# A change to a kernel

A Trainium2 kernel in raw Bass. Each change is traced through the code before it is run; then its result is given, and at the end why.

## The kernel

This version passes the check below. Parts that the changes do not touch are left out, as marked.

~~~python
from collections import namedtuple
from contextlib import ExitStack
import concourse.bass as bass
from concourse import mybir
ALU = mybir.AluOpType
ACT = mybir.ActivationFunctionType
AX = mybir.AxisListType
F32 = mybir.dt.float32
F32R = mybir.dt.float32r
BF16 = mybir.dt.bfloat16
P = 128
BANK = 512
RING = 3
TURN_BANKS = 4
TURN_BY_ACT = (True, True, False, True)
QG = 256
LEAD = 3
FRONT = 0.7
EXP_LAG = 2
LN_EPS = 1e-5
MASKED = -2.38e38
LOWEST = -3.4e38
PRIMED = 1
MOD_MIN = 0.25
# ... lines 25 to 28 left out
    taken = [0]
    def emit(kind, g=0, h=0, r=0, j=0, c=0):
        bank = use = 0
        if kind in ("proj", "vproj", "score", "bcast", "out"):
            bank, use = taken[0] % RING, taken[0] // RING
            taken[0] += 1
        n = counts.get(kind, 0)
        counts[kind] = n + 1
        steps.append(Step(kind, g, h, r, j, c, bank, use, n))
    def finish_row():
        g, r, _ = waiting.pop(0)
        emit("exp", g=g, h=r % 2, r=r)
        if r == 3:
            emit("sum", g=g)
    def run(item):
        kind, at = item
        emit(kind, **at)
        if kind == "score" and at["c"] == chunks(at["g"]) - 1:
            waiting.append((at["g"], at["r"], len(steps)))
        while waiting and len(steps) - waiting[0][2] >= EXP_LAG:
            finish_row()
    def project(c):
        return [("proj", dict(h=h, j=j, c=c)) for j in range(2) for h in range(2)] + [("vproj", dict(c=c))]
    def scores(g):
        return [("score", dict(g=g, h=r % 2, r=r, c=c)) for r in range(4) for c in range(chunks(g))]
    def turns(g):
        out = [("turn", dict(g=g, j=0)), ("turn", dict(g=g, j=1)), ("bcast", dict(g=g)), ("pv", dict(g=g, j=0))]
        for j in range(2, 2 * g + 2):
            out += [("turn", dict(g=g, j=j)), ("pv", dict(g=g, j=j - 1))]
        out += [("pv", dict(g=g, j=2 * g + 1)), ("norm", dict(g=g))]
        if g and g % 2 == 0:
            out.insert(6, ("out", dict(c=g // 2 - 1)))
        return out
# ... lines 62 to 79 left out
def chunks(g):
    return (2 * g + 2 + 3) // 4
def adaln_block(nc, x, w_qkv, w_out, Wr, br, W1, b1, W2, b2, c_in, wmod, out):
    _, S, E = x.shape
    _, H, D3 = w_qkv.shape
    D = D3 // 3
    NE, FF, _ = W1.shape
    T = S // P
    NC = S // BANK
    TPC = BANK // P
    FT = FF // P
    PAIRS = H // 2
    GROUPS = S // QG
    Q_SCALE = float(D) ** -0.5
    assert E == P and D == 64 and Q_SCALE == 0.125 and FF == BANK
    steps, uses, counts = plan_pair(S)
    ring_tail = [PAIRS * u for u in uses]
    with ExitStack() as ctx:
        def sb(name, shape, dt=F32):
            return ctx.enter_context(nc.sbuf_tensor(name, shape, dt))
        def sem(name):
            return ctx.enter_context(nc.semaphore(name))
        x_sb = sb("x_sb", [P, T, E])
        hT = sb("hT", [P, S])
# ... lines 104 to 106 left out
        v_sb = sb("v_sb", [P, T, P])
# ... lines 108 to 110 left out
        probs = sb("probs", [P, 2, 4, S])
        pT = sb("pT", [P, TURN_BANKS, BANK])
        rinv_b = sb("rinv_b", [P, 2, QG])
        oT = sb("oT", [P, S])
        accT = sb("accT", [P, S])
# ... lines 116 to 121 left out
        ident = sb("ident", [P, P])
        ident_r = sb("ident_r", [P, P], F32R)
        ident_b = sb("ident_b", [P, P], BF16)
        causal = sb("causal", [P, P])
        causal_b = sb("causal_b", [P, P], BF16)
        w1_rows = sb("w1_rows", [P, NE * FT, E])
        w2_rows = probs[:, 1, 0:2, :].rearrange("p r s -> p (r s)").rearrange(
            "p (e f) -> p e f", e=NE)
        b1_rows = sb("b1_rows", [NE * FT, P])
        b1T = sb("b1T", [P, NE * FT])
        b2_sb = sb("b2_sb", [NE, E])
        wr_rows = sb("wr_rows", [NE, E])
        wrT = sb("wrT", [P, NE])
        br_b = sb("br_b", [P, NE])
# ... lines 136 to 141 left out
        mod = sb("mod", [P, 8])
# ... lines 143 to 160 left out
        top_no = sb("top_no", [P, T, NE])
        first_no = sb("first_no", [P, T])
        onehot = sb("onehot", [P, T, NE])
        onehotT = pT[0:NE, :, :].rearrange("p n s -> p (n s)")
        ps = ctx.enter_context(nc.psum_tensor("ps", [P, 8, BANK], F32))
        ps_ring = ps[:, 0:RING, :]
        ps_turn = ps[:, RING:RING + TURN_BANKS, :]
        ps_o = ps[:, 7, :]
        ps_five = ps[:, 0:5, :]
        ps_two = ps[:, 5:7, :]
        x_in = [sem(f"x_in{c}") for c in range(NC)]
        mod_in = sem("mod_in")
        late_in = sem("late_in")
        w2_in = sem("w2_in")
        small_turned = sem("small_turned")
        small_ready = sem("small_ready")
        ident_made = sem("ident_made")
# ... lines 178 to 192 left out
        bank_free = [sem(f"bank_free{b}") for b in range(RING)]
# ... lines 194 to 197 left out
        pT_full = sem("pT_full")
        exp_done = sem("exp_done")
        pT_taken = [sem(f"pT_taken{b}") for b in range(TURN_BANKS)]
        pv_done = sem("pv_done")
        o_ready = sem("o_ready")
# ... lines 203 to 205 left out
        w_turned = sem("w_turned")
        w_by_act = sem("w_by_act")
        w_by_dve = sem("w_by_dve")
        logits_full = sem("logits_full")
        onehot_ready = sem("onehot_ready")
        onehot_turned = sem("onehot_turned")
        onehotT_ready = sem("onehotT_ready")
        b2_full = sem("b2_full")
        b2_taken = sem("b2_taken")
        hid_full = sem("hid_full")
        hid_by_act = sem("hid_by_act")
        hid_by_dve = sem("hid_by_dve")
        y_full = sem("y_full")
        y_used = sem("y_used")
        out_ready = sem("out_ready")
        out_stored = sem("out_stored")
        x_tiles = x.rearrange("a (t p) e -> p (a t) e", p=P)
        out_tiles = out.rearrange("a (t p) e -> p (a t) e", p=P)
        w_qkv_heads = w_qkv.rearrange("e h d -> h e d")
        w_qkv_pairs = w_qkv.rearrange("e (n h) d -> n e h d", h=2)
        w_out_pairs = w_out.rearrange("(n h) d e -> n (h d) e", h=2)
        hid = [oT, accT]
        w1T = probs[:, 0, 0:2, :].rearrange("p r s -> p (r s)")
        w2T = probs[:, 0, 2:4, :].rearrange("p r s -> p (r s)").rearrange(
            "p (e f d) -> p e f d", e=NE, f=FT)
        moe = v_sb
        def width(s):
            keys = (2 * s.g + s.r // 2 + 1) * P
            return min(BANK, keys - s.c * BANK)
        block = ctx.enter_context(nc.Block())
        @block.sync
        def _(sp):
            def load_pair(pair):
                for twice in range(2):
                    for h in range(2):
                        sp.dma_start(w_qk[:, h, :, twice, :],
                                     w_qkv_heads[2 * pair + h, :, 0:2 * D].rearrange("e (j d) -> e j d", j=2)
                                     ).then_inc(w_in, 16)
                sp.dma_start(w_v[:].rearrange("e (h d) -> e h d", h=2),
                             w_qkv_pairs[pair, :, :, 2 * D:3 * D]).then_inc(w_in, 16)
            for c in range(NC):
                sp.dma_start(x_sb[:, TPC * c:TPC * c + TPC, :],
                             x_tiles[:, TPC * c:TPC * c + TPC, :]).then_inc(x_in[c], 16)
                if c == 0:
                    sp.dma_start(c_col[:], c_in.rearrange("a e -> e a")).then_inc(mod_in, 16)
                    sp.dma_start(wmod_sb, wmod).then_inc(mod_in, 16)
            load_pair(0)
            sp.dma_start(wo_pair[:], w_out_pairs[0]).then_inc(wo_in, 16)
            sp.dma_start(w1_rows[:], W1.rearrange("e (f p) d -> p (e f) d", p=P)).then_inc(late_in, 16)
            sp.dma_start(b1_rows[:], b1.rearrange("e (f p) -> (e f) p", p=P)).then_inc(late_in, 16)
            sp.dma_start(b2_sb[:], b2).then_inc(late_in, 16)
            sp.dma_start(wr_rows[:], Wr).then_inc(late_in, 16)
            sp.dma_start(br_b[:], br.rearrange("(a n) -> a n", a=1).broadcast_to([P, NE])).then_inc(late_in, 16)
            last_vproj = [s for s in steps if s.kind == "vproj"][-1]
            last_out = [s for s in steps if s.kind == "out"][-1]
            with sp.Fori(0, PAIRS - 1) as pair:
                sp.wait_ge(bank_free[last_vproj.bank], pair * uses[last_vproj.bank] + last_vproj.use + 1 + PRIMED)
                load_pair(pair + 1)
                sp.wait_ge(bank_free[last_out.bank], pair * uses[last_out.bank] + last_out.use + 1 + PRIMED)
                sp.dma_start(wo_pair[:], w_out_pairs[pair + 1]).then_inc(wo_in, 16)
            sp.wait_ge(pT_full, PAIRS * counts["turn"] + PRIMED)
            sp.dma_start(w2_rows, W2.rearrange("e d f -> d e f")).then_inc(w2_in, 16)
            for c in range(NC):
                sp.wait_ge(out_ready, c + 1)
                sp.dma_start(out_tiles[:, TPC * c:TPC * c + TPC, :],
                             moe[:, TPC * c:TPC * c + TPC, :]).then_inc(out_stored, 16)
            sp.wait_ge(out_stored, 16 * NC)
        @block.gpsimd
        def _(pool):
            nc.gpsimd.memset(ident[:], 0.0).then_inc(ident_made, 1)
            nc.gpsimd.memset(causal[:], 0.0).then_inc(ident_made, 1)
            nc.gpsimd.iota(expert_no[:], pattern=[[1, NE]], base=-NE, channel_multiplier=0,
                           allow_small_or_imprecise_dtypes=True).then_inc(ident_made, 1)
            pool.wait_ge(ident_made, 3)
            nc.gpsimd.affine_select(out=ident[:], in_=ident[:], compare_op=ALU.not_equal, fill=1.0,
                                    base=0, pattern=[[-1, P]], channel_multiplier=1).then_inc(ident_made, 1)
            nc.gpsimd.affine_select(out=causal[:], in_=causal[:], compare_op=ALU.is_ge, fill=MASKED,
                                    base=0, pattern=[[-1, P]], channel_multiplier=1).then_inc(ident_made, 1)
        @block.tensor
        def _(pe):
            for primed in (pT_full, pv_done, y_full):
                pe.sem_inc(primed, PRIMED)
            pe.wait_ge(silu_done, 1)
            for j in range(6):
                pe.matmul(ps_o[:, j:j + 1], wmod_sb[:, E * j:E * j + E], c_silu[:], start=True, stop=True)
            pe.matmul(ps_o[:, E:2 * E], c_silu[:].to_broadcast([P, P]), wmod_sb[:, 5 * E:6 * E],
                      start=True, stop=True).then_inc(mod_full, 1)
            def turn_tokens(base):
                for c in range(NC):
                    pe.wait_ge(norm_ready, base + c + 1)
                    if c >= 2:
                        pe.wait_ge(h_ready, base + c - 1)
                    for t in range(TPC):
                        m = pe.transpose(ps_two[:, c % 2, P * t:P * t + P],
                                         accT[:, (TPC * c + t) * P:(TPC * c + t + 1) * P], ident[:])
                    m.then_inc(turn_full, 1)
            pe.wait_ge(ident_made, 5)
            turn_tokens(0)
            pe.wait_ge(ident_cast, 3)
            pe.wait_ge(h_ready, NC)
            with pe.Fori(0, PAIRS) as pair:
                def free(s):
                    pe.wait_ge(bank_free[s.bank], pair * uses[s.bank] + s.use + PRIMED)
                projected = {s.c: s for s in steps if s.kind == "proj"}
                v_projected = {s.c: s for s in steps if s.kind == "vproj"}
                turns_per_bank = counts["turn"] // TURN_BANKS
                for s in steps:
# ... lines 313 to 373 left out
                    elif s.kind == "out":
                        if s.n == 0:
                            pe.wait_ge(wo_in, pair * 16 + 16)
                        pe.wait_ge(o_ready, pair * GROUPS + 2 * s.c + 2 + PRIMED)
                        free(s)
                        pe.matmul(ps_ring[:, s.bank, :], wo_pair[:], oT[:, s.c * BANK:(s.c + 1) * BANK],
                                  start=True, stop=True).then_inc(bank_full[s.bank], 1)
            pe.wait_ge(gated, 1)
            pe.wait_ge(late_in, 16 * 5)
            pe.transpose(ps_five[:, 4, 0:NE * FT], b1_rows[:], ident[0:NE * FT, 0:NE * FT])
            pe.transpose(ps_five[:, 4, NE * FT:NE * FT + NE], wr_rows[:], ident[0:NE, 0:NE]).then_inc(small_turned, 1)
            for c in range(NC):
                if c >= 2:
# ... lines 387 to 392 left out
            turn_tokens(NC)
            pe.wait_ge(h_ready, 2 * NC)
            pe.wait_ge(small_ready, 1)
            for t in range(T):
                m = pe.matmul(ps_o[:, t * NE:t * NE + NE], hT[:, t * P:t * P + P], wrT[:], start=True, stop=True)
            m.then_inc(logits_full, 1)
            pe.wait_ge(w2_in, 16)
            for n in range(2 * NE):
                if n >= 4:
                    pe.wait_ge(w_by_act if n % 2 == 0 else w_by_dve, n // 2 - 1)
                for f in range(FT):
                    e = n // 2
                    rows = w1_rows[:, e * FT + f, :] if n % 2 == 0 else w2_rows[:, e, f * P:(f + 1) * P]
                    m = pe.transpose(ps_five[:, n % 4, P * f:P * f + P], rows, ident[:])
                m.then_inc(w_turned, 1)
            pe.wait_ge(onehot_ready, 1)
            for c in range(NC):
                if c >= 2:
                    pe.wait_ge(onehotT_ready, c - 1)
                for t in range(TPC):
                    m = pe.transpose(ps_two[0:NE, c % 2, P * t:P * t + P], onehot[:, TPC * c + t, :], ident[:])
                m.then_inc(onehot_turned, 1)
            pe.wait_ge(w_by_act, NE)
            pe.wait_ge(w_by_dve, NE)
            for c in range(NC):
                pe.wait_ge(onehotT_ready, c + 1)
                for t in range(TPC):
                    i = TPC * c + t
                    m = pe.matmul(ps_five[:, c, P * t:P * t + P], onehotT[:, P * i:P * i + P], b2_sb[:],
                                  start=True, stop=True)
                m.then_inc(b2_full, 1)
            pe.wait_ge(b2_taken, NC)
            with pe.Fori(0, NC) as c:
                def hidden(e):
                    for f in range(FT):
                        taken = max(0, (e - 1) * (FT // 2) + f // 2 + 1) if e else 0
                        pe.wait_ge(hid_by_act if f % 2 == 0 else hid_by_dve, c * (NE * FT // 2) + taken + PRIMED)
                        pe.matmul(ps_five[:, f, :], w1T[:, (e * FT + f) * P:(e * FT + f + 1) * P],
                                  hT[:, bass.ds(c * BANK, BANK)], start=True, stop=True).then_inc(hid_full, 1)
                def output(e):
                    pe.wait_ge(hid_by_act, c * (NE * FT // 2) + (e + 1) * (FT // 2) + PRIMED)
                    pe.wait_ge(hid_by_dve, c * (NE * FT // 2) + (e + 1) * (FT // 2) + PRIMED)
                    pe.wait_ge(y_used, c * NE + max(0, e - 1) + PRIMED)
                    for t in range(TPC):
                        for f in range(FT):
                            m = pe.matmul(ps_two[:, e % 2, P * t:P * t + P],
                                          hid[e % 2][:, f * BANK + t * P:f * BANK + (t + 1) * P],
                                          w2T[:, e, f, :], start=(f == 0), stop=(f == FT - 1))
                    m.then_inc(y_full, 1)
                hidden(0)
                for e in range(1, NE):
                    hidden(e)
                    output(e - 1)
                output(NE - 1)
        @block.scalar
        def _(act):
            act.sem_inc(hid_by_act, PRIMED)
            act.wait_ge(mod_in, 32)
            act.activation(c_exp[:], c_col[:], ACT.Exp, scale=-1.0).then_inc(c_exp_done, 1)
            def take_h(base, scale_col, bias_col):
                act.wait_ge(var_ready, base // NC + 1)
                act.activation(std[:], var_eps[:], ACT.Sqrt).then_inc(sqrt_done, 1)
                act.wait_ge(mod_done, 1)
                for c in range(NC):
                    act.wait_ge(turn_full, base + c + 1)
                    act.activation(hT[:, c * BANK:(c + 1) * BANK], ps_two[:, c % 2, :], ACT.Identity,
                                   bias=mod[:, bias_col:bias_col + 1],
                                   scale=mod[:, scale_col:scale_col + 1]).then_inc(h_ready, 1)
            take_h(0, 6, 0)
            with act.Fori(0, PAIRS) as pair:
                def full(s):
                    act.wait_ge(bank_full[s.bank], pair * uses[s.bank] + s.use + 1)
                for s in steps:
# ... lines 466 to 485 left out
                    elif s.kind == "bcast":
                        full(s)
                        act.wait_ge(o_ready, pair * GROUPS + max(0, s.g - 1) + PRIMED)
                        act.copy(rinv_b[:, s.g % 2, :], ps_ring[:, s.bank, 0:QG]).then_inc(bank_free[s.bank], 1)
            take_h(NC, 7, 3)
            for n in range(0, 2 * NE, 2):
                act.wait_ge(w_turned, n + 1)
                act.copy(w1T[:, n // 2 * FF:(n // 2 + 1) * FF], ps_five[:, n % 4, :]).then_inc(w_by_act, 1)
            for c in range(NC):
                act.wait_ge(onehot_turned, c + 1)
                act.copy(onehotT[:, c * BANK:(c + 1) * BANK], ps_two[0:NE, c % 2, :]).then_inc(onehotT_ready, 1)
            for c in range(NC):
                act.wait_ge(b2_full, c + 1)
                act.copy(moe[:, TPC * c:TPC * c + TPC, :].rearrange("p t d -> p (t d)"),
                         ps_five[:, c, :]).then_inc(b2_taken, 1)
            act.wait_ge(small_ready, 1)
            with act.Fori(0, NC) as c:
                for e in range(NE):
                    for f in range(0, FT, 2):
                        act.wait_ge(hid_full, c * (NE * FT) + e * FT + f + 1)
                        if f == 0:
                            act.wait_ge(y_full, c * NE + max(0, e - 1) + PRIMED)
                        act.activation(hid[e % 2][:, f * BANK:(f + 1) * BANK], ps_five[:, f, :], ACT.Relu,
                                       bias=b1T[:, e * FT + f:e * FT + f + 1]).then_inc(hid_by_act, 1)
        @block.vector
        def _(dve):
            chained = [0]
            def link(ins):
                chained[0] += 1
                ins.then_inc(dve_chain, 1)
                dve.wait_ge(dve_chain, chained[0])
            for primed in [o_ready, hid_by_dve, y_used] + bank_free + pT_taken:
                dve.sem_inc(primed, PRIMED)
            dve.wait_ge(c_exp_done, 1)
            link(dve.tensor_scalar(c_den[:], c_exp[:], 1.0, None, ALU.add))
            link(dve.reciprocal(c_rec[:], c_den[:]))
            dve.tensor_tensor(c_silu[:], c_rec[:], c_col[:], ALU.mult).then_inc(silu_done, 1)
            def normalise(time):
                for c in range(NC):
                    if time == 0:
                        dve.wait_ge(x_in[c], 16)
                    for t in range(TPC * c, TPC * c + TPC):
                        m = dve.bn_stats(stats[:, t, :], x_sb[:, t, :])
                link(m)
                for t in range(T):
                    m = dve.bn_aggr(mean_var[:, t, :], stats[:, t, :])
                link(m)
                dve.tensor_scalar(var_eps[:], mean_var[:, :, 1], LN_EPS, None, ALU.add).then_inc(var_ready, 1)
                dve.wait_ge(var_ready, time + 1)
                dve.wait_ge(sqrt_done, time + 1)
                link(dve.reciprocal(rough[:], std[:]))
                link(dve.tensor_tensor(newton[:], rough[:], rough[:], ALU.mult))
                link(dve.tensor_tensor(newton[:], newton[:], var_eps[:], ALU.mult))
                link(dve.tensor_scalar(newton[:], newton[:], -0.5, 1.5, ALU.mult, ALU.add))
                link(dve.tensor_tensor(rstd[:], rough[:], newton[:], ALU.mult))
                for t in range(T):
                    m = dve.tensor_scalar(accT[:, t * P:(t + 1) * P], x_sb[:, t, :], mean_var[:, t, 0:1],
                                          rstd[:, t:t + 1], ALU.subtract, ALU.mult)
                    if t % TPC == TPC - 1:
                        m.then_inc(norm_ready, 1)
# ... lines 546 to 562 left out
                m = dve.scalar_tensor_tensor(out=gate[:], in0=sign[:], scalar=-1.0, in1=size[:],
                                             op0=ALU.add, op1=ALU.mult)
            m.then_inc(mod_done, 1)
            dve.wait_ge(ident_made, 5)
            dve.tensor_copy(ident_r[:], ident[:]).then_inc(ident_cast, 1)
            dve.tensor_copy(ident_b[:], ident[:]).then_inc(ident_cast, 1)
            dve.tensor_copy(causal_b[:], causal[:]).then_inc(ident_cast, 1)
            dve.wait_ge(turn_full, NC)
            dve.memset(accT[:], 0.0).then_inc(acc_zeroed, 1)
            dve.wait_ge(acc_zeroed, 1)
            with dve.Fori(0, PAIRS) as pair:
                def full(s):
                    dve.wait_ge(bank_full[s.bank], pair * uses[s.bank] + s.use + 1)
                for s in steps:
# ... lines 577 to 634 left out
            for c in range(NC):
                dve.wait_ge(back_full, c + 1)
                xs = x_sb[:, TPC * c:TPC * c + TPC, :].rearrange("p t d -> p (t d)")
                dve.tensor_tensor(xs, ps_two[:, c % 2, :], xs, ALU.add).then_inc(back_used, 1)
            dve.wait_ge(small_turned, 1)
            dve.tensor_copy(b1T[:], ps_five[:, 4, 0:NE * FT])
            dve.tensor_copy(wrT[:], ps_five[:, 4, NE * FT:NE * FT + NE]).then_inc(small_ready, 1)
            dve.wait_ge(back_used, NC)
            normalise(1)
            dve.wait_ge(logits_full, 1)
            dve.wait_ge(late_in, 16 * 5)
            link(dve.tensor_tensor(logits[:], ps_o[:, 0:T * NE].rearrange("p (t n) -> p t n", t=T),
                                   br_b[:].unsqueeze(1).broadcast_to([P, T, NE]), ALU.add))
            link(dve.tensor_reduce(top[:], logits[:], AX.X, ALU.max))
            link(dve.tensor_tensor(is_top[:], logits[:], top[:].unsqueeze(2).broadcast_to([P, T, NE]), ALU.is_equal))
            link(dve.tensor_tensor(top_no[:], is_top[:], expert_no[:].unsqueeze(1).broadcast_to([P, T, NE]), ALU.mult))
            link(dve.tensor_reduce(first_no[:], top_no[:], AX.X, ALU.min))
            dve.tensor_tensor(onehot[:], expert_no[:].unsqueeze(1).broadcast_to([P, T, NE]),
                              first_no[:].unsqueeze(2).broadcast_to([P, T, NE]), ALU.is_equal).then_inc(onehot_ready, 1)
            for n in range(1, 2 * NE, 2):
                dve.wait_ge(w_turned, n + 1)
                dve.tensor_copy(w2T[:, n // 2, :, :].rearrange("p f d -> p (f d)"),
                                ps_five[:, n % 4, :]).then_inc(w_by_dve, 1)
            dve.wait_ge(b2_taken, NC)
            dve.wait_ge(onehot_ready, 1)
            with dve.Fori(0, NC) as c:
                def hidden(e):
                    for f in range(1, FT, 2):
                        dve.wait_ge(hid_full, c * (NE * FT) + e * FT + f + 1)
                        if f == 1:
                            dve.wait_ge(y_full, c * NE + max(0, e - 1) + PRIMED)
                        dve.tensor_scalar(hid[e % 2][:, f * BANK:(f + 1) * BANK], ps_five[:, f, :],
                                          b1T[:, e * FT + f:e * FT + f + 1], 0.0, ALU.add,
                                          ALU.max).then_inc(hid_by_dve, 1)
                def add(e):
                    dve.wait_ge(y_full, c * NE + e + 1 + PRIMED)
                    dve.wait_ge(y_used, c * NE + e + PRIMED)
                    for t in range(TPC):
                        sum_t = moe[:, bass.ds(c * TPC + t, 1), :]
                        m = dve.scalar_tensor_tensor(
                            out=sum_t, in0=ps_two[:, e % 2, P * t:P * t + P].unsqueeze(1),
                            scalar=onehot[:, bass.ds(c * TPC + t, 1), e],
                            in1=sum_t, op0=ALU.mult, op1=ALU.add)
                    m.then_inc(y_used, 1)
                hidden(0)
                for e in range(1, NE):
                    hidden(e)
                    add(e - 1)
                add(NE - 1)
            dve.wait_ge(y_used, NC * NE + PRIMED)
            for c in range(NC):
                part = moe[:, TPC * c:TPC * c + TPC, :]
                link(dve.tensor_tensor(part, part, gate_b[:].unsqueeze(1).broadcast_to([P, TPC, E]), ALU.mult))
                dve.tensor_tensor(part, part, x_sb[:, TPC * c:TPC * c + TPC, :], ALU.add).then_inc(out_ready, 1)
_INS = ['L0_attn_x', 'L0_attn_w_qkv', 'L0_attn_w_out', 'L0_ffn_Wr', 'L0_ffn_br', 'L0_ffn_W1', 'L0_ffn_b1',
        'L0_ffn_W2', 'L0_ffn_b2', 'L0_c', 'L0_wmod']
_OUTS = [((1, 2048, 128), 'float32')]
def kernel(**inputs):
# ... lines 693 to 698 left out
    for name in _INS:
        a = _np.ascontiguousarray(inputs[name])
        arrays[f"in_{name}_dram"] = a
        args.append(nc.dram_tensor(f"in_{name}_dram", a.shape, _mybir.dt.from_np(a.dtype), kind="ExternalInput").ap())
    for i, (shape, dtype) in enumerate(_OUTS):
        dt = _mybir.dt.from_np(_np.dtype(dtype))
        args.append(nc.dram_tensor(f"out_{i}_dram", shape, dt, kind="ExternalOutput").ap())
# ... lines 706 to 710 left out
~~~

## The check

Each version is built for the chip and then run in the instruction-level simulator with its race detector on. The run must end, and the outputs must be finite and agree with the reference within bounds. A version can fail by a data race, a semaphore race, a deadlock, NaN or inf, wrong values, a read of memory that it has not written, or a refusal by the build. The simulator fills memory that was never written with NaN and refuses most reads of bytes that still belong to an earlier tile.

## Change 1, to the kernel above

~~~diff
--- before.py
+++ after.py
@@ -7,12 +7,13 @@
 AX = mybir.AxisListType
 F32 = mybir.dt.float32
 F32R = mybir.dt.float32r
+I32 = mybir.dt.int32
 BF16 = mybir.dt.bfloat16
 P = 128
 BANK = 512
 RING = 3
 TURN_BANKS = 4
-TURN_BY_ACT = (True, True, False, True)
+TURN_BY_ACT = (True, True, True, False)
 QG = 256
 LEAD = 3
 FRONT = 0.7
@@ -91,6 +92,10 @@
     PAIRS = H // 2
     GROUPS = S // QG
     Q_SCALE = float(D) ** -0.5
+    BODY = 8
+    ROUNDS = -(-(T + NE - 1) // BODY)
+    SLOTS = ROUNDS * BODY
+    EXPERT = 2 * FF + FT + E
     assert E == P and D == 64 and Q_SCALE == 0.125 and FF == BANK
     steps, uses, counts = plan_pair(S)
     ring_tail = [PAIRS * u for u in uses]
@@ -125,11 +130,13 @@
         causal = sb("causal", [P, P])
         causal_b = sb("causal_b", [P, P], BF16)
         w1_rows = sb("w1_rows", [P, NE * FT, E])
-        w2_rows = probs[:, 1, 0:2, :].rearrange("p r s -> p (r s)").rearrange(
+        after = probs[:].rearrange("p a r s -> p (a r s)")
+        experts = after[:, 0:NE * EXPERT].rearrange("p (e c) -> p e c", e=NE)
+        w2_rows = after[:, NE * EXPERT:NE * EXPERT + NE * FF].rearrange(
             "p (e f) -> p e f", e=NE)
+        chosen = after[:, NE * EXPERT:(NE + 4) * EXPERT].rearrange(
+            "p (s c) -> p s c", s=4)
         b1_rows = sb("b1_rows", [NE * FT, P])
-        b1T = sb("b1T", [P, NE * FT])
-        b2_sb = sb("b2_sb", [NE, E])
         wr_rows = sb("wr_rows", [NE, E])
         wrT = sb("wrT", [P, NE])
         br_b = sb("br_b", [P, NE])
@@ -161,7 +168,23 @@
         top_no = sb("top_no", [P, T, NE])
         first_no = sb("first_no", [P, T])
         onehot = sb("onehot", [P, T, NE])
-        onehotT = pT[0:NE, :, :].rearrange("p n s -> p (n s)")
+        PAD_T, PAD_E = T // 2, NE // 2
+        upto_t = [sb(f"upto_t{i}", [P, PAD_T + T, NE]) for i in range(2)]
+        upto_e = [sb(f"upto_e{i}", [P, PAD_E + NE]) for i in range(2)]
+        steps_of_p = sb("steps_of_p", [P, T])
+        above = sb("above", [P, NE, T])
+        slot_parts = sb("slot_parts", [P, T, NE])
+        slot_f = sb("slot_f", [P, T])
+        slot = sb("slot", [P, T], I32)
+        tile_nos = sb("tile_nos", [P, SLOTS + 1])
+        ended = sb("ended", [P, SLOTS + 1, NE])
+        expert_f = sb("expert_f", [P, SLOTS + 1])
+        tile_expert = sb("tile_expert", [P, SLOTS + 1], I32)
+        earlier = sb("earlier", [P, P])
+        ones = sb("ones", [P, P])
+        zeros = sb("zeros", [P, P])
+        x_sorted = nc.dram_tensor("x_sorted", [(SLOTS + 4) * P, E], F32).ap()
+        y_sorted = nc.dram_tensor("y_sorted", [SLOTS * P, E], F32).ap()
         ps = ctx.enter_context(nc.psum_tensor("ps", [P, 8, BANK], F32))
         ps_ring = ps[:, 0:RING, :]
         ps_turn = ps[:, RING:RING + TURN_BANKS, :]
@@ -208,15 +231,22 @@
         w_by_dve = sem("w_by_dve")
         logits_full = sem("logits_full")
         onehot_ready = sem("onehot_ready")
-        onehot_turned = sem("onehot_turned")
-        onehotT_ready = sem("onehotT_ready")
-        b2_full = sem("b2_full")
-        b2_taken = sem("b2_taken")
+        sort_full = sem("sort_full")
+        slots_ready = sem("slots_ready")
+        chosen_known = sem("chosen_known")
+        scattered = sem("scattered")
+        zero_made = sem("zero_made")
+        zero_stored = sem("zero_stored")
+        tile_read = [sem(f"tile_read{k}") for k in range(4)]
+        tile_turned = sem("tile_turned")
+        tile_h_ready = sem("tile_h_ready")
+        expert_copied = sem("expert_copied")
         hid_full = sem("hid_full")
-        hid_by_act = sem("hid_by_act")
-        hid_by_dve = sem("hid_by_dve")
+        hid_ready = sem("hid_ready")
         y_full = sem("y_full")
-        y_used = sem("y_used")
+        y_taken = sem("y_taken")
+        y_stored = [sem(f"y_stored{k}") for k in range(4)]
+        gathered = [sem(f"gathered{c}") for c in range(NC)]
         out_ready = sem("out_ready")
         out_stored = sem("out_stored")
         x_tiles = x.rearrange("a (t p) e -> p (a t) e", p=P)
@@ -224,11 +254,13 @@
         w_qkv_heads = w_qkv.rearrange("e h d -> h e d")
         w_qkv_pairs = w_qkv.rearrange("e (n h) d -> n e h d", h=2)
         w_out_pairs = w_out.rearrange("(n h) d e -> n (h d) e", h=2)
-        hid = [oT, accT]
-        w1T = probs[:, 0, 0:2, :].rearrange("p r s -> p (r s)")
-        w2T = probs[:, 0, 2:4, :].rearrange("p r s -> p (r s)").rearrange(
-            "p (e f d) -> p e f d", e=NE, f=FT)
-        moe = v_sb
+        tile_in = v_sb[:, 0:4, :]
+        tile_hT = v_sb[:, 4:6, :]
+        tile_y = v_sb[:, 8:12, :]
+        hidT = oT[:].rearrange("p (s f n) -> p s f n", s=4, f=FT)
+        y_back = accT[:].rearrange("p (t d) -> p t d", t=T)
+        x_sorted_tiles = x_sorted.rearrange("(i p) d -> i p d", p=P)
+        y_sorted_tiles = y_sorted.rearrange("(i p) d -> i p d", p=P)
         def width(s):
             keys = (2 * s.g + s.r // 2 + 1) * P
             return min(BANK, keys - s.c * BANK)
@@ -253,8 +285,10 @@
             sp.dma_start(wo_pair[:], w_out_pairs[0]).then_inc(wo_in, 16)
             sp.dma_start(w1_rows[:], W1.rearrange("e (f p) d -> p (e f) d", p=P)).then_inc(late_in, 16)
             sp.dma_start(b1_rows[:], b1.rearrange("e (f p) -> (e f) p", p=P)).then_inc(late_in, 16)
-            sp.dma_start(b2_sb[:], b2).then_inc(late_in, 16)
             sp.dma_start(wr_rows[:], Wr).then_inc(late_in, 16)
+            sp.wait_ge(zero_made, 1)
+            sp.dma_start(x_sorted.rearrange("(i p) d -> p i d", p=P),
+                         zeros[:].unsqueeze(1).broadcast_to([P, SLOTS + 4, E])).then_inc(zero_stored, 16)
             sp.dma_start(br_b[:], br.rearrange("(a n) -> a n", a=1).broadcast_to([P, NE])).then_inc(late_in, 16)
             last_vproj = [s for s in steps if s.kind == "vproj"][-1]
             last_out = [s for s in steps if s.kind == "out"][-1]
@@ -265,10 +299,24 @@
                 sp.dma_start(wo_pair[:], w_out_pairs[pair + 1]).then_inc(wo_in, 16)
             sp.wait_ge(pT_full, PAIRS * counts["turn"] + PRIMED)
             sp.dma_start(w2_rows, W2.rearrange("e d f -> d e f")).then_inc(w2_in, 16)
+            sp.dma_start(experts[:, :, 2 * FF + FT:EXPERT],
+                         b2.rearrange("(a e) d -> a e d", a=1).broadcast_to([P, NE, E])).then_inc(w2_in, 16)
+            sp.wait_ge(scattered, 16 * T)
+            for k in range(4):
+                sp.dma_start(tile_in[:, k, :], x_sorted_tiles[k]).then_inc(tile_read[k], 16)
+            with sp.Fori(0, ROUNDS) as rnd:
+                for k in range(BODY):
+                    sp.wait_ge(tile_turned, rnd * BODY + k + 1)
+                    sp.dma_start(tile_in[:, k % 4, :],
+                                 x_sorted_tiles[rnd * BODY + k + 4]).then_inc(tile_read[k % 4], 16)
+                    sp.wait_ge(y_taken, rnd * BODY + k + 1 + PRIMED)
+                    sp.dma_start(y_sorted_tiles[rnd * BODY + k], tile_y[:, k % 4, :]).then_inc(y_stored[k % 4], 16)
             for c in range(NC):
                 sp.wait_ge(out_ready, c + 1)
                 sp.dma_start(out_tiles[:, TPC * c:TPC * c + TPC, :],
-                             moe[:, TPC * c:TPC * c + TPC, :]).then_inc(out_stored, 16)
+                             y_back[:, TPC * c:TPC * c + TPC, :]).then_inc(out_stored, 16)
+            for k in range(4):
+                sp.wait_ge(tile_read[k], 16 * (SLOTS // 4 + 1))
             sp.wait_ge(out_stored, 16 * NC)
         @block.gpsimd
         def _(pool):
@@ -276,14 +324,33 @@
             nc.gpsimd.memset(causal[:], 0.0).then_inc(ident_made, 1)
             nc.gpsimd.iota(expert_no[:], pattern=[[1, NE]], base=-NE, channel_multiplier=0,
                            allow_small_or_imprecise_dtypes=True).then_inc(ident_made, 1)
-            pool.wait_ge(ident_made, 3)
+            nc.gpsimd.iota(steps_of_p[:], pattern=[[P, T]], base=0, channel_multiplier=0,
+                           allow_small_or_imprecise_dtypes=True).then_inc(ident_made, 1)
+            nc.gpsimd.iota(tile_nos[:], pattern=[[1, SLOTS + 1]], base=0, channel_multiplier=0,
+                           allow_small_or_imprecise_dtypes=True).then_inc(ident_made, 1)
+            nc.gpsimd.memset(ones[:], 1.0).then_inc(ident_made, 1)
+            pool.wait_ge(ident_made, 6)
             nc.gpsimd.affine_select(out=ident[:], in_=ident[:], compare_op=ALU.not_equal, fill=1.0,
                                     base=0, pattern=[[-1, P]], channel_multiplier=1).then_inc(ident_made, 1)
             nc.gpsimd.affine_select(out=causal[:], in_=causal[:], compare_op=ALU.is_ge, fill=MASKED,
                                     base=0, pattern=[[-1, P]], channel_multiplier=1).then_inc(ident_made, 1)
+            nc.gpsimd.affine_select(out=earlier[:], in_=ones[:], compare_op=ALU.is_ge, fill=0.0,
+                                    base=-1, pattern=[[1, P]], channel_multiplier=-1).then_inc(ident_made, 1)
+            nc.gpsimd.memset(zeros[:], 0.0).then_inc(zero_made, 1)
+            pool.wait_ge(slots_ready, 1)
+            pool.wait_ge(zero_stored, 16)
+            for t in range(T):
+                pool.indirect_dma_start(x_sorted, bass.IndirectOffsetOnAxis(slot[:, t:t + 1], 0),
+                                        accT[:, t * P:(t + 1) * P], None).then_inc(scattered, 16)
+            pool.wait_ge(scattered, 16 * T)
+            for k in range(4):
+                pool.wait_ge(y_stored[k], 16 * (SLOTS // 4) + PRIMED)
+            for t in range(T):
+                pool.indirect_dma_start(y_back[:, t, :], None, y_sorted,
+                                        bass.IndirectOffsetOnAxis(slot[:, t:t + 1], 0)).then_inc(gathered[t // TPC], 16)
         @block.tensor
         def _(pe):
-            for primed in (pT_full, pv_done, y_full):
+            for primed in (pT_full, pv_done, hid_full, y_full):
                 pe.sem_inc(primed, PRIMED)
             pe.wait_ge(silu_done, 1)
             for j in range(6):
@@ -299,7 +366,7 @@
                         m = pe.transpose(ps_two[:, c % 2, P * t:P * t + P],
                                          accT[:, (TPC * c + t) * P:(TPC * c + t + 1) * P], ident[:])
                     m.then_inc(turn_full, 1)
-            pe.wait_ge(ident_made, 5)
+            pe.wait_ge(ident_made, 9)
             turn_tokens(0)
             pe.wait_ge(ident_cast, 3)
             pe.wait_ge(h_ready, NC)
@@ -379,7 +446,7 @@
                         pe.matmul(ps_ring[:, s.bank, :], wo_pair[:], oT[:, s.c * BANK:(s.c + 1) * BANK],
                                   start=True, stop=True).then_inc(bank_full[s.bank], 1)
             pe.wait_ge(gated, 1)
-            pe.wait_ge(late_in, 16 * 5)
+            pe.wait_ge(late_in, 16 * 4)
             pe.transpose(ps_five[:, 4, 0:NE * FT], b1_rows[:], ident[0:NE * FT, 0:NE * FT])
             pe.transpose(ps_five[:, 4, NE * FT:NE * FT + NE], wr_rows[:], ident[0:NE, 0:NE]).then_inc(small_turned, 1)
             for c in range(NC):
@@ -396,7 +463,11 @@
             for t in range(T):
                 m = pe.matmul(ps_o[:, t * NE:t * NE + NE], hT[:, t * P:t * P + P], wrT[:], start=True, stop=True)
             m.then_inc(logits_full, 1)
-            pe.wait_ge(w2_in, 16)
+            pe.wait_ge(onehot_ready, 1)
+            flat = onehot[:].rearrange("p t n -> p (t n)")
+            pe.matmul(ps_two[:, 0, 0:T * NE], earlier[:], flat, start=True, stop=True)
+            pe.matmul(ps_two[:, 1, 0:T * NE], ones[:], flat, start=True, stop=True).then_inc(sort_full, 1)
+            pe.wait_ge(w2_in, 32)
             for n in range(2 * NE):
                 if n >= 4:
                     pe.wait_ge(w_by_act if n % 2 == 0 else w_by_dve, n // 2 - 1)
@@ -405,48 +476,42 @@
                     rows = w1_rows[:, e * FT + f, :] if n % 2 == 0 else w2_rows[:, e, f * P:(f + 1) * P]
                     m = pe.transpose(ps_five[:, n % 4, P * f:P * f + P], rows, ident[:])
                 m.then_inc(w_turned, 1)
-            pe.wait_ge(onehot_ready, 1)
-            for c in range(NC):
-                if c >= 2:
-                    pe.wait_ge(onehotT_ready, c - 1)
-                for t in range(TPC):
-                    m = pe.transpose(ps_two[0:NE, c % 2, P * t:P * t + P], onehot[:, TPC * c + t, :], ident[:])
-                m.then_inc(onehot_turned, 1)
             pe.wait_ge(w_by_act, NE)
             pe.wait_ge(w_by_dve, NE)
-            for c in range(NC):
-                pe.wait_ge(onehotT_ready, c + 1)
-                for t in range(TPC):
-                    i = TPC * c + t
-                    m = pe.matmul(ps_five[:, c, P * t:P * t + P], onehotT[:, P * i:P * i + P], b2_sb[:],
-                                  start=True, stop=True)
-                m.then_inc(b2_full, 1)
-            pe.wait_ge(b2_taken, NC)
-            with pe.Fori(0, NC) as c:
-                def hidden(e):
+            with pe.Fori(0, ROUNDS) as rnd:
+                def turn(k):
+                    pe.wait_ge(tile_read[k % 4], rnd * (16 * BODY // 4) + 16 * (k // 4) + 16)
+                    pe.wait_ge(tile_h_ready, rnd * BODY + max(0, k - 1) + PRIMED)
+                    pe.transpose(ps_two[:, k % 2, 0:P], tile_in[:, k % 4, :], ident[:]).then_inc(tile_turned, 1)
+                def hidden(k):
+                    pe.wait_ge(tile_h_ready, rnd * BODY + k + 1 + PRIMED)
+                    pe.wait_ge(expert_copied, rnd * BODY + k + 1)
+                    pe.wait_ge(hid_ready, rnd * BODY + max(0, k - 1) + PRIMED)
                     for f in range(FT):
-                        taken = max(0, (e - 1) * (FT // 2) + f // 2 + 1) if e else 0
-                        pe.wait_ge(hid_by_act if f % 2 == 0 else hid_by_dve, c * (NE * FT // 2) + taken + PRIMED)
-                        pe.matmul(ps_five[:, f, :], w1T[:, (e * FT + f) * P:(e * FT + f + 1) * P],
-                                  hT[:, bass.ds(c * BANK, BANK)], start=True, stop=True).then_inc(hid_full, 1)
-                def output(e):
-                    pe.wait_ge(hid_by_act, c * (NE * FT // 2) + (e + 1) * (FT // 2) + PRIMED)
-                    pe.wait_ge(hid_by_dve, c * (NE * FT // 2) + (e + 1) * (FT // 2) + PRIMED)
-                    pe.wait_ge(y_used, c * NE + max(0, e - 1) + PRIMED)
-                    for t in range(TPC):
-                        for f in range(FT):
-                            m = pe.matmul(ps_two[:, e % 2, P * t:P * t + P],
-                                          hid[e % 2][:, f * BANK + t * P:f * BANK + (t + 1) * P],
-                                          w2T[:, e, f, :], start=(f == 0), stop=(f == FT - 1))
+                        m = pe.matmul(ps_five[:, k % 2, f * P:(f + 1) * P], chosen[:, k % 4, f * P:(f + 1) * P],
+                                      tile_hT[:, k % 2, :], start=True, stop=True)
+                    m.then_inc(hid_full, 1)
+                def output(k):
+                    pe.wait_ge(hid_ready, rnd * BODY + k + 1 + PRIMED)
+                    pe.wait_ge(y_taken, rnd * BODY + max(0, k - 1) + PRIMED)
+                    for f in range(FT):
+                        m = pe.matmul(ps_five[:, 2 + k % 2, 0:E], hidT[:, k % 4, f, :],
+                                      chosen[:, k % 4, FF + f * E:FF + (f + 1) * E], start=(f == 0),
+                                      stop=(f == FT - 1))
                     m.then_inc(y_full, 1)
-                hidden(0)
-                for e in range(1, NE):
-                    hidden(e)
-                    output(e - 1)
-                output(NE - 1)
+                turn(0)
+                for k in range(BODY):
+                    if k + 1 < BODY:
+                        turn(k + 1)
+                    hidden(k)
+                    if k >= 2:
+                        output(k - 2)
+                output(BODY - 2)
+                output(BODY - 1)
         @block.scalar
         def _(act):
-            act.sem_inc(hid_by_act, PRIMED)
+            for primed in (tile_h_ready, hid_ready):
+                act.sem_inc(primed, PRIMED)
             act.wait_ge(mod_in, 32)
             act.activation(c_exp[:], c_col[:], ACT.Exp, scale=-1.0).then_inc(c_exp_done, 1)
             def take_h(base, scale_col, bias_col):
@@ -490,23 +555,25 @@
             take_h(NC, 7, 3)
             for n in range(0, 2 * NE, 2):
                 act.wait_ge(w_turned, n + 1)
-                act.copy(w1T[:, n // 2 * FF:(n // 2 + 1) * FF], ps_five[:, n % 4, :]).then_inc(w_by_act, 1)
-            for c in range(NC):
-                act.wait_ge(onehot_turned, c + 1)
-                act.copy(onehotT[:, c * BANK:(c + 1) * BANK], ps_two[0:NE, c % 2, :]).then_inc(onehotT_ready, 1)
-            for c in range(NC):
-                act.wait_ge(b2_full, c + 1)
-                act.copy(moe[:, TPC * c:TPC * c + TPC, :].rearrange("p t d -> p (t d)"),
-                         ps_five[:, c, :]).then_inc(b2_taken, 1)
-            act.wait_ge(small_ready, 1)
-            with act.Fori(0, NC) as c:
-                for e in range(NE):
-                    for f in range(0, FT, 2):
-                        act.wait_ge(hid_full, c * (NE * FT) + e * FT + f + 1)
-                        if f == 0:
-                            act.wait_ge(y_full, c * NE + max(0, e - 1) + PRIMED)
-                        act.activation(hid[e % 2][:, f * BANK:(f + 1) * BANK], ps_five[:, f, :], ACT.Relu,
-                                       bias=b1T[:, e * FT + f:e * FT + f + 1]).then_inc(hid_by_act, 1)
+                act.copy(experts[:, n // 2, 0:FF], ps_five[:, n % 4, :]).then_inc(w_by_act, 1)
+            with act.Fori(0, ROUNDS) as rnd:
+                def modulate(k):
+                    act.wait_ge(tile_turned, rnd * BODY + k + 1)
+                    act.wait_ge(hid_full, rnd * BODY + max(0, k - 1) + PRIMED)
+                    act.activation(tile_hT[:, k % 2, :], ps_two[:, k % 2, 0:P], ACT.Identity,
+                                   bias=mod[:, 3:4], scale=mod[:, 7:8]).then_inc(tile_h_ready, 1)
+                def rectify(k):
+                    act.wait_ge(hid_full, rnd * BODY + k + 1 + PRIMED)
+                    act.wait_ge(y_full, rnd * BODY + max(0, k - 3) + PRIMED)
+                    for f in range(FT):
+                        m = act.activation(hidT[:, k % 4, f, :], ps_five[:, k % 2, f * P:(f + 1) * P], ACT.Relu,
+                                           bias=chosen[:, k % 4, 2 * FF + f:2 * FF + f + 1])
+                    m.then_inc(hid_ready, 1)
+                modulate(0)
+                for k in range(BODY):
+                    if k + 1 < BODY:
+                        modulate(k + 1)
+                    rectify(k)
         @block.vector
         def _(dve):
             chained = [0]
@@ -514,7 +581,7 @@
                 chained[0] += 1
                 ins.then_inc(dve_chain, 1)
                 dve.wait_ge(dve_chain, chained[0])
-            for primed in [o_ready, hid_by_dve, y_used] + bank_free + pT_taken:
+            for primed in [o_ready, y_taken] + bank_free + pT_taken + y_stored:
                 dve.sem_inc(primed, PRIMED)
             dve.wait_ge(c_exp_done, 1)
             link(dve.tensor_scalar(c_den[:], c_exp[:], 1.0, None, ALU.add))
@@ -563,10 +630,12 @@
                 m = dve.scalar_tensor_tensor(out=gate[:], in0=sign[:], scalar=-1.0, in1=size[:],
                                              op0=ALU.add, op1=ALU.mult)
             m.then_inc(mod_done, 1)
-            dve.wait_ge(ident_made, 5)
+            dve.wait_ge(ident_made, 9)
             dve.tensor_copy(ident_r[:], ident[:]).then_inc(ident_cast, 1)
             dve.tensor_copy(ident_b[:], ident[:]).then_inc(ident_cast, 1)
             dve.tensor_copy(causal_b[:], causal[:]).then_inc(ident_cast, 1)
+            for padded in upto_t + upto_e:
+                dve.memset(padded[:], 0.0)
             dve.wait_ge(turn_full, NC)
             dve.memset(accT[:], 0.0).then_inc(acc_zeroed, 1)
             dve.wait_ge(acc_zeroed, 1)
@@ -637,12 +706,13 @@
                 xs = x_sb[:, TPC * c:TPC * c + TPC, :].rearrange("p t d -> p (t d)")
                 dve.tensor_tensor(xs, ps_two[:, c % 2, :], xs, ALU.add).then_inc(back_used, 1)
             dve.wait_ge(small_turned, 1)
-            dve.tensor_copy(b1T[:], ps_five[:, 4, 0:NE * FT])
+            dve.tensor_copy(experts[:, :, 2 * FF:2 * FF + FT],
+                            ps_five[:, 4, 0:NE * FT].rearrange("p (e f) -> p e f", e=NE))
             dve.tensor_copy(wrT[:], ps_five[:, 4, NE * FT:NE * FT + NE]).then_inc(small_ready, 1)
             dve.wait_ge(back_used, NC)
             normalise(1)
             dve.wait_ge(logits_full, 1)
-            dve.wait_ge(late_in, 16 * 5)
+            dve.wait_ge(late_in, 16 * 4)
             link(dve.tensor_tensor(logits[:], ps_o[:, 0:T * NE].rearrange("p (t n) -> p t n", t=T),
                                    br_b[:].unsqueeze(1).broadcast_to([P, T, NE]), ALU.add))
             link(dve.tensor_reduce(top[:], logits[:], AX.X, ALU.max))
@@ -651,39 +721,61 @@
             link(dve.tensor_reduce(first_no[:], top_no[:], AX.X, ALU.min))
             dve.tensor_tensor(onehot[:], expert_no[:].unsqueeze(1).broadcast_to([P, T, NE]),
                               first_no[:].unsqueeze(2).broadcast_to([P, T, NE]), ALU.is_equal).then_inc(onehot_ready, 1)
+            by_t = lambda ap: ap.unsqueeze(1).broadcast_to([P, T, NE])
+            dve.wait_ge(onehot_ready, 1)
+            dve.wait_ge(sort_full, 1)
+            link(dve.tensor_copy(upto_t[0][:, PAD_T:, :], ps_two[:, 1, 0:T * NE].rearrange("p (t n) -> p t n", t=T)))
+            at, shift = 0, 1
+            while shift < T:
+                link(dve.tensor_tensor(upto_t[1 - at][:, PAD_T:, :], upto_t[at][:, PAD_T:, :],
+                                       upto_t[at][:, PAD_T - shift:PAD_T + T - shift, :], ALU.add))
+                at, shift = 1 - at, 2 * shift
+            counted = upto_t[at]
+            link(dve.tensor_tensor(above[:], counted[:, PAD_T + T - 1, :].unsqueeze(2).broadcast_to([P, NE, T]),
+                                   steps_of_p[:].unsqueeze(1).broadcast_to([P, NE, T]), ALU.is_gt))
+            link(dve.tensor_reduce(upto_e[0][:, PAD_E:], above[:], AX.X, ALU.add))
+            at, shift = 0, 1
+            while shift < NE:
+                link(dve.tensor_tensor(upto_e[1 - at][:, PAD_E:], upto_e[at][:, PAD_E:],
+                                       upto_e[at][:, PAD_E - shift:PAD_E + NE - shift], ALU.add))
+                at, shift = 1 - at, 2 * shift
+            ends = upto_e[at]
+            link(dve.tensor_tensor(slot_parts[:], ps_two[:, 0, 0:T * NE].rearrange("p (t n) -> p t n", t=T),
+                                   counted[:, PAD_T - 1:PAD_T + T - 1, :], ALU.add))
+            link(dve.scalar_tensor_tensor(out=slot_parts[:], in0=by_t(ends[:, PAD_E - 1:PAD_E + NE - 1]),
+                                          scalar=float(P), in1=slot_parts[:], op0=ALU.mult, op1=ALU.add))
+            link(dve.tensor_tensor(slot_parts[:], slot_parts[:], onehot[:], ALU.mult))
+            link(dve.tensor_reduce(slot_f[:], slot_parts[:], AX.X, ALU.add))
+            dve.tensor_copy(slot[:], slot_f[:]).then_inc(slots_ready, 1)
+            link(dve.tensor_tensor(ended[:], ends[:, PAD_E:].unsqueeze(1).broadcast_to([P, SLOTS + 1, NE]),
+                                   tile_nos[:].unsqueeze(2).broadcast_to([P, SLOTS + 1, NE]), ALU.is_le))
+            link(dve.tensor_reduce(expert_f[:], ended[:], AX.X, ALU.add))
+            link(dve.tensor_scalar(expert_f[:], expert_f[:], float(NE - 1), None, ALU.min))
+            dve.tensor_copy(tile_expert[:], expert_f[:]).then_inc(chosen_known, 1)
             for n in range(1, 2 * NE, 2):
                 dve.wait_ge(w_turned, n + 1)
-                dve.tensor_copy(w2T[:, n // 2, :, :].rearrange("p f d -> p (f d)"),
+                dve.tensor_copy(experts[:, n // 2, FF:2 * FF],
                                 ps_five[:, n % 4, :]).then_inc(w_by_dve, 1)
-            dve.wait_ge(b2_taken, NC)
-            dve.wait_ge(onehot_ready, 1)
-            with dve.Fori(0, NC) as c:
-                def hidden(e):
-                    for f in range(1, FT, 2):
-                        dve.wait_ge(hid_full, c * (NE * FT) + e * FT + f + 1)
-                        if f == 1:
-                            dve.wait_ge(y_full, c * NE + max(0, e - 1) + PRIMED)
-                        dve.tensor_scalar(hid[e % 2][:, f * BANK:(f + 1) * BANK], ps_five[:, f, :],
-                                          b1T[:, e * FT + f:e * FT + f + 1], 0.0, ALU.add,
-                                          ALU.max).then_inc(hid_by_dve, 1)
-                def add(e):
-                    dve.wait_ge(y_full, c * NE + e + 1 + PRIMED)
-                    dve.wait_ge(y_used, c * NE + e + PRIMED)
-                    for t in range(TPC):
-                        sum_t = moe[:, bass.ds(c * TPC + t, 1), :]
-                        m = dve.scalar_tensor_tensor(
-                            out=sum_t, in0=ps_two[:, e % 2, P * t:P * t + P].unsqueeze(1),
-                            scalar=onehot[:, bass.ds(c * TPC + t, 1), e],
-                            in1=sum_t, op0=ALU.mult, op1=ALU.add)
-                    m.then_inc(y_used, 1)
-                hidden(0)
-                for e in range(1, NE):
-                    hidden(e)
-                    add(e - 1)
-                add(NE - 1)
-            dve.wait_ge(y_used, NC * NE + PRIMED)
+            dve.wait_ge(w_by_act, NE)
+            dve.wait_ge(w_by_dve, NE)
+            dve.wait_ge(w_turned, 2 * NE)
+            dve.wait_ge(chosen_known, 1)
+            def copy_expert(i, slot_no):
+                expert = dve.value_load(tile_expert[0:1, bass.ds(i, 1)], min_val=0, max_val=NE - 1)
+                dve.tensor_copy(chosen[:, slot_no:slot_no + 1, :],
+                                experts[:, bass.ds(expert, 1), :]).then_inc(expert_copied, 1)
+            copy_expert(0, 0)
+            with dve.Fori(0, ROUNDS) as rnd:
+                for k in range(BODY):
+                    dve.wait_ge(y_taken, rnd * BODY + max(0, k - 2) + PRIMED)
+                    copy_expert(rnd * BODY + k + 1, (k + 1) % 4)
+                    dve.wait_ge(y_full, rnd * BODY + k + 1 + PRIMED)
+                    dve.wait_ge(y_stored[k % 4], rnd * (16 * BODY // 4) + 16 * (k // 4) + PRIMED)
+                    dve.tensor_tensor(tile_y[:, k % 4, :], ps_five[:, 2 + k % 2, 0:E],
+                                      chosen[:, k % 4, 2 * FF + FT:EXPERT], ALU.add).then_inc(y_taken, 1)
             for c in range(NC):
-                part = moe[:, TPC * c:TPC * c + TPC, :]
+                dve.wait_ge(gathered[c], 16 * TPC)
+                part = y_back[:, TPC * c:TPC * c + TPC, :]
                 link(dve.tensor_tensor(part, part, gate_b[:].unsqueeze(1).broadcast_to([P, TPC, E]), ALU.mult))
                 dve.tensor_tensor(part, part, x_sb[:, TPC * c:TPC * c + TPC, :], ALU.add).then_inc(out_ready, 1)
 _INS = ['L0_attn_x', 'L0_attn_w_qkv', 'L0_attn_w_out', 'L0_ffn_Wr', 'L0_ffn_br', 'L0_ffn_W1', 'L0_ffn_b1',
~~~

### Trace

1. The hunks, in the diff's order.
- Constants: `I32`; `TURN_BY_ACT` gives turn bank 3, not 2, to the vector engine. `BODY`, `ROUNDS`, `SLOTS` and `EXPERT` are new.
- SBUF: `experts` and `chosen` are new views of `probs`, and `w2_rows` moves within it; sorting tiles are added; `x_sorted` and `y_sorted` are in DRAM.
- Semaphores: `onehot_turned`, `onehotT_ready` and the b2 ones go; `sort_full`, `slots_ready`, `tile_read`, `expert_copied`, `hid_ready`, `y_taken`, `y_stored`, `gathered` and others come.
- Views: `tile_in`, `tile_hT` and `tile_y` in `v_sb`, `hidT` in `oT`, `y_back` in `accT`.
- Sync: zero fill, b2 broadcast, tile loads and stores.
- Pool: more constants, scatter and gather.
- Tensor: sort matmuls, then a loop of turn, hidden and output.
- Scalar: `modulate` and `rectify`. Vector: slot arithmetic, `copy_expert`, the y add.

2. Sizes. `T` is 2048/128 = 16 and FT = 4. NE is not printed; take 8 for the sums. T+NE-1 = 23, so ROUNDS = 3 and SLOTS = 24. EXPERT = 1024+4+128 = 1156. `experts` is 0..9248, `w2_rows` 9248..13344 and `chosen` 9248..13872, inside the 16384 columns of `probs`. Does `chosen` overwrite `w2_rows` too early? `dve.wait_ge(w_turned, 2 * NE)` stands before the first `copy_expert`, after every transpose has read its rows. The new small tiles add a few KiB; the total cannot be formed, because some allocations are left out.

3. `ident_made`: memset, memset, iota, iota, iota, memset give 6, matching `pool.wait_ge(ident_made, 6)`; three selects give 9, matching both waits of 9. `earlier` keeps 1 where -1 - k + p >= 0, so p > k: a strict rank. `zeros` is written before `zero_made`, and the scatter waits for `zero_stored` 16.

4. `late_in` now has w1, b1, wr and br: 4 x 16 = 64, as both waits say. `w2_in` has W2 and b2: 32, as the tensor queue waits. Both DMAs follow the wait for all turns on `pT_full`, so the transposes have finished with `probs`.

5. Slot arithmetic. Shifts 1, 2, 4 and 8 read back at most 8 columns, and PAD_T = 8. The expert scan shifts 1, 2 and 4 with PAD_E = 4. The pads are zeroed by memsets ahead of the `acc_zeroed` wait on the same queue. The rank plus the exclusive prefix plus 128 times the exclusive tile count gives each token a unique row below 23*128. `tile_expert` has 25 entries, so reading entry 24 stays inside.

6. Sort banks. The two matmuls write `ps_two` after `h_ready` reaches 2*NC. The vector engine reads them before its w2 copies, and the tensor queue waits for `w_by_dve` NE before reusing `ps_two`. That closes the overwrite.

7. Tile loads. Slot k of `tile_read` gets one DMA ahead of the loop and two per round, total 7*16 = 112, equal to the final wait 16*(24/4+1). For tile 0 `turn` waits 16; for tile 4, 32. The refill of a slot waits for `tile_turned`, so only one DMA per slot is in flight. The last load reads tile 27 of 28.

8. `y_stored` is raised by 1 by the vector queue and by 16 per DMA. The Trainium skill's page "DMA: Bandwidth & Descriptors" says a DMA semaphore must be 0 at its first DMA use. Tile 4 waits 17, which is 1 plus a full 16; the final wait is 97 = 1 + 96. The counts agree, but the rule of that page is not kept. Whether the simulator objects is not shown by the code. This stays an open risk.

9. Can the expert loop's queues always advance? Start with the vector queue. `copy_expert(0, 0)` makes `expert_copied` 1. Trip k=0: the `y_taken` wait is for 0+PRIMED = 1, met by priming; `copy_expert(1, 1)` makes `expert_copied` 2. Next is `dve.wait_ge(y_full, rnd * BODY + k + 1 + PRIMED)`, for 2. `y_full` holds the primed 1, so it needs the first `output`. The copy for tile 2 is in trip k=1, behind this wait.

10. Tensor queue, round 0. `turn(0)` waits `tile_read[0]` 16. k=0: `turn(1)`, then `hidden(0)` waits `tile_h_ready` 2, `expert_copied` 1 and `hid_ready` 1, all reachable. k=1: `turn(2)` waits `tile_h_ready` 2, met by `modulate(0)`; `hidden(1)` waits `tile_h_ready` 3, `expert_copied` 2 and `hid_ready` 1. All are met. k=2: `turn(3)` waits `tile_h_ready` 3, met by `modulate(1)`. `hidden(2)` waits `tile_h_ready` 4, `expert_copied` 3 and `hid_ready` 2.

11. Scalar queue meanwhile: `modulate(2)` waits `hid_full` 2, met by `hidden(0)`; `rectify(0)` raises `hid_ready` to 2. So `tile_h_ready` 4 arrives, and `hid_ready` 2 as well. Only `expert_copied` 3 is missing.

12. Who raises `expert_copied` to 3? Only `copy_expert`, in vector trip k=1, behind `y_full` 2. Who raises `y_full` to 2? Only `m.then_inc(y_full, 1)` in `output(0)`. The tensor code has `hidden(k)` and then `if k >= 2: output(k - 2)`, so `output(0)` comes behind `hidden(2)` in the same in-order stream. `hidden(2)` waits for the third copy, that copy waits for `output(0)`, and `output(0)` waits behind `hidden(2)`. No priming helps: `expert_copied` is unprimed, and the 1 in `y_full` is already counted in its wait. The cycle does not depend on data or timing.

13. Remaining places. Bank reuse in the loop is ordered: hidden uses banks 0 and 1, output 2 and 3, turns 5 and 6. Reuse of a `chosen` slot waits for `y_taken` of the tile that held it, four tiles before the one copied in. The effect of the new `TURN_BY_ACT` depends on left-out lines. Gather into `accT` follows the scatter wait and the `y_stored` waits, and is not reached.

14. Weighing. The semaphore priming on `y_stored` is only a possible objection. The cycle of step 12 is met on every schedule, in the first round at tile 2, after the sort and the scatter. The forecast is that the tensor queue stops at `hidden(2)` with `expert_copied` at 2, the vector queue at `y_full` with 1, and the run does not end.

Verdict before the run: it deadlocks (chance of passing: 3 in 100).

### Result

The version deadlocked.

~~~text
DeadlockException: Deadlock detected!
simulate(): machine quiescent with 5 timeline(s) still parked — deadlock:
  Core 0: PE waits for DVE, DVE waits for PE.
  The program has branches, so an instruction said to be still to come may never run.
  Core 0: PE is stuck at I-1817 (EventSemaphore, just before kernel.py:491): expert_copied (Sem162) is 2 and must be >= 3. DVE I-3564 (TensorCopy, kernel.py:765) adds 1 on each pass of its loop, and DVE is stuck in that loop at I-3843; 7 more instructions would add to it.
  Core 0: DVE is stuck at I-3843 (FusedRegOps, just before kernel.py:774): y_full (Sem165) is 1 and must be >= 2. PE I-1827 (Matmult, kernel.py:498) would add 1, but comes 9 instructions after I-1817, where PE is stuck; 7 more instructions would add to it.
  Core 0: ACT is stuck at I-2560 (EventSemaphore, just before kernel.py:569): hid_full (Sem163) is 3 and must be >= 4. PE I-1797 (Matmult, kernel.py:491) adds 1 on each pass of its loop, and PE is stuck in that loop at I-1817; 7 more instructions would add to it.
  Core 0: SP is stuck at I-3806 (FusedRegOps, just before kernel.py:313): y_taken (Sem166) is 1 and must be >= 2. DVE I-3579 (TensorTensor, kernel.py:774) would add 1, but comes 1 instruction after I-3843, where DVE is stuck; 7 more instructions would add to it.
  Core 0: PL is stuck at I-319 (EventSemaphore, just before kernel.py:349): y_stored0 (Sem167) is 1 and must be >= 97. SP I-149 (DMACopy, kernel.py:313) would add 16, but comes 1 instruction after I-3806, where SP is stuck; 1 more instruction would add to it.
~~~

## Trying a fix

Step 12 found this cycle: PE at `expert_copied` 2 of 3, DVE at `y_full` 1 of 2. ACT, SP and PL wait behind it. A repair must put `output(k - 1)` before `hidden(k + 1)`; a one-tile lag does so without enlarging `tile_expert`.

~~~diff
--- before.py
+++ after.py
@@ -505,7 +505,6 @@
                         turn(k + 1)
                     hidden(k)
-                    if k >= 2:
-                        output(k - 2)
-                output(BODY - 2)
+                    if k >= 1:
+                        output(k - 1)
                 output(BODY - 1)
         @block.scalar
~~~

`output(0)` now follows `hidden(1)`, whose two copies exist, so `y_full` reaches 2 and the third copy runs. Each round still issues eight outputs, so totals, banks and slot waits are unchanged, and `rectify(k - 1)` needs nothing beyond `hidden(k - 1)`. The remaining risk is what the deadlock hid: the mixed increments of `y_stored`, the gather, and the values after the sort. These weigh less than the closed cycle. Chance of passing: 82 in 100.

The patched version passed the check.

The run confirms that a lag of one tile breaks the cycle, and the check accepted what the deadlock hid; the patched version was not run on a chip. It is a cure, giving up the two-tile lag of `output`. "A repair must put `output(k - 1)` before `hidden(k + 1)`" is too strong: copying each expert one tile earlier, with `tile_expert` and the slot wait adapted, would also serve.

## Why change 1 failed

Each queue meets its waits in program order, and a semaphore cycle inside that order never ends. Before the change the tensor loop read `w1T` and `w2T`, complete before it began, so no copy per tile fed it.

A chip would be harmed too: the cycle depends on neither data nor timing, and the Trainium skill's page "Debugging Trainium Hangs" lists unsatisfiable semaphore waits among the usual causes.

The trace in hindsight. The trace's forecast was right. Step 12 decided it, built on steps 9 to 11, and these hold.

Step 2 assumed NE = 8. The printed wait of 97 for `y_stored0` confirms SLOTS = 24, though not NE itself.

The doubt of step 8, raising `y_stored` by 1 before its first DMA, stands in the patched version as well, where the simulator accepted it. The skill's rule that a DMA semaphore be 0 at first use still speaks against it on a chip; not run. The `TURN_BY_ACT` doubt of step 13 rested on left-out lines; that change also stands in the patched version, which passed.

To carry over. When a producer is pipelined so that its output for tile k comes after its wait for the input of a later tile, count how many items the feeding queue issues before it first waits for that output. Here three were needed and two were issued.
